# A change to a kernel

A Trainium2 kernel in raw Bass. Each change is traced through the code before it is run; then its result is given, and at the end why.

## The inputs

The reference program's inputs, by name, type and shape:

~~~text
L0_attn_X: float32 [32, 256, 128]
L0_attn_Wq: float32 [128, 1024]
L0_attn_bq: float32 [1024]
L0_attn_Wk: float32 [128, 1024]
L0_attn_Wv: float32 [128, 1024]
L0_attn_Wproj: float32 [1024, 128]
L0_attn_bproj: float32 [128]
L0_attn_Wr: float32 [128, 160]
L0_attn_br: float32 [160]
L0_attn_b_nd: float32 [10, 128]
L0_ffn_router_w: float32 [8, 128]
L0_ffn_w1: float32 [8, 512, 128]
L0_ffn_b1: float32 [8, 512]
L0_ffn_w2: float32 [8, 128, 512]
L0_ffn_b2: float32 [8, 128]
~~~

## The kernel

This version passes the check below. Parts that the changes do not touch are left out, as marked.

~~~python
from contextlib import ExitStack
import concourse.bass as bass
from concourse import mybir
ALU = mybir.AluOpType
ACT = mybir.ActivationFunctionType
AX_X = mybir.AxisListType.X
F32 = mybir.dt.float32
F32R = mybir.dt.float32r
U32 = mybir.dt.uint32
I32 = mybir.dt.int32
P = 128
BANK = 512
NEG = -1.0e9
BIG = 3.0e38
EPS = 1e-5
def at(start, size):
    return slice(start, start + size) if isinstance(start, int) else bass.ds(start, size)
def here(i, h, heads, start):
    return heads if h >= 0 else not isinstance(i, int) or i > start
def wait_from(engine, semaphore, value):
    if not isinstance(value, int) or value > 0:
        engine.wait_ge(semaphore, value)
def wait_apart(engine, semaphore, value, met):
    if isinstance(value, int):
        wait_from(engine, semaphore, value)
    else:
        value = engine.to_reg(value)
        engine.wait_ge(met, 1)
        engine.wait_ge(semaphore, value)
def build(nc, X, Wq, bq, Wk, Wv, Wproj, bproj, Wr, br, b_nd, router_w, w1, b1, w2, b2, out):
    B, T, E = X.shape
    NB, WIN = b_nd.shape
    H = Wr.shape[1] // NB
    DQ = Wq.shape[1] // H
    NX, FF, _ = w1.shape
    TILES = B * T // P
    PAIRS = H // 2
    FC = FF // P
    BLOCKS = B * T // BANK
    PER = BANK // P
    TOP = 2
    PLACES = (TOP * B * T - NX) // BANK + NX
    HALF = B // 2
    GROUPS = H // PER
    RS = 3 * PER * NB
    SCALE = 1.0 / float(DQ) ** 0.5
    QB = 4
    assert E == P and WIN == P and T == 2 * P and 2 * DQ == P and FC == 4 and NX == 8 and H == 16
    ctx = ExitStack()
    with ctx:
        top = [((nc.sbuf_base + 31) // 32) * 32]
        def sb(name, shape, dt=F32):
            size = 4
            for n in shape[1:]:
                size *= n
            t = nc.alloc_sbuf_tensor_at(name, shape, dt, offset=top[0])
            top[0] += (size + 31) // 32 * 32
            return t
        def sem(name):
            return ctx.enter_context(nc.semaphore(name))
        acc = sb("acc", [P, TILES, E])
        xnT = sb("xnT", [P, B * T])
        wm_hi = sb("wm_hi", [P, H, P], F32R)
        wm_lo = sb("wm_lo", [P, H, P], F32R)
        wr_hi = sb("wr_hi", [P, GROUPS * RS], F32R)
        wr_lo = sb("wr_lo", [P, GROUPS * RS], F32R)
        basis = sb("basis", [RS, BANK], F32R)
# ... lines 68 to 151 left out
        val = sb("val", [P, 2, H * DQ])
        br_rep = sb("br_rep", [NB, H, P])
        gst = sb("gst", [P, 2, BANK])
        xg_hi = sb("xg_hi", [P, T], F32R)
        xg_lo = sb("xg_lo", [P, T], F32R)
        xq_hi = sb("xq_hi", [P, 2 * T], F32R)
        xq_lo = sb("xq_lo", [P, 2 * T], F32R)
        r_hi = sb("r_hi", [RS, BANK], F32R)
        rT = sb("rT", [RS, 2, BANK], F32R)
        qry = sb("qry", [P, QB, P])
        qry_hi = sb("qry_hi", [P, QB, P], F32R)
        qry_lo = sb("qry_lo", [P, QB, P], F32R)
# ... lines 164 to 174 left out
        gbias = sb("gbias", [P, H * P])
        assert top[0] - H * P * 4 - PER * TOP * 4 - (TOP + 1) * PER * E * 4 >= experts_end
        assert top[0] <= nc.sbuf_usable_end, top[0]
        ps = ctx.enter_context(nc.psum_tensor("ps", [P, 8, BANK], F32))
        ROW = 2 * P
        skew = nc.dram_tensor("skew", [2 * H * P * ROW], F32)
        xn_d = nc.dram_tensor("xn_d", [B * T, E], F32)
        x_place = nc.dram_tensor("x_place", [PLACES * BANK, E], F32)
        y_place = nc.dram_tensor("y_place", [PLACES * BANK, E], F32)
        w1_d = nc.dram_tensor("w1_d", [NX, P, ROW1], F32)
        w2_d = nc.dram_tensor("w2_d", [NX, P, ROW2], F32)
        def skew_rows(tile, head, count, first, size, pitch):
            return bass.AP(skew, (tile * H + head) * P * ROW + first,
                           [[pitch, P], [P * ROW, count], [1, size]])
# ... lines 189 to 250 left out
        val_made = sem("val_made")
        g_staged = sem("g_staged")
        r_high = sem("r_high")
        r_made = sem("r_made")
        skew_out = [sem(f"skew_out{n}") for n in range(2)]
        skew_in = [sem(f"skew_in{u}") for u in range(2 * GROUPS)]
        q_psum = sem("q_psum")
        q_made = sem("q_made")
        q_low = sem("q_low")
# ... lines 260 to 271 left out
        PREP = [("w2", NX, False), ("small", 5, False), ("wq", 2, False), ("wk", 2, False),
                ("brev", 1, False), ("qbias", 2, False), ("wm", 4, True), ("w1", NX, True)]
        FIRST, SPLITS_BEFORE = {}, []
        n = s = 0
        for name, count, split in PREP:
# ... lines 277 to 281 left out
        PREP_GROUPS, PREP_SPLITS = n, s
        RING = 4
        XT_BANK, LGT_BANK, LG_BANK = (4, 5), 6, 7
        H_BANK, Y_BANK, XB_BANK = (0, 1, 2, 3), (4, 5), (6, 7)
        Q_BANK, S_BANK, PT_BANK, HEAD_BANK, MISC_BANK, OUT_BANK = (0, 1), (2, 3), 4, 5, 6, 7
        UNITS = [(0, "v", 0, 0, 0), (1, "v", 0, 1, 0), (2, "g", 3, 0, 0), (3, "g", 3, 1, 0), (4, "v", 1, 0, 0),
                 (5, "v", 1, 1, 0), (8, "r", 0, 0, 1), (9, "r", 1, 0, 1), (10, "g", 0, 0, 1), (11, "g", 0, 1, 1),
                 (12, "g", 1, 0, 1), (13, "g", 1, 1, 1), (14, "g", 2, 0, 1), (15, "g", 2, 1, 1)]
        START = [("r", k, 0) for k in range(2)] + [("g", g, t) for g in range(GROUPS - 1) for t in range(2)]
        LAG = 6
        LAST_OWN = 6
        G_UNITS = 2 * GROUPS
        def wm_heads(w, k):
            a = 8 * (k // 2)
            return w[:, a:a + 8, :].rearrange("p (n two) e -> p two n e", two=2)[:, k % 2, :, :]
        def bank4(g):
            return ps[:, g % RING, :].rearrange("p (n e) -> p n e", n=4)
# ... lines 299 to 333 left out
            def keep_rows(k, u):
                wait_apart(sp, xn_made, k + 1, w2_in)
                sp.dma_start(xn_v[:, at(PER * k, PER), :], xn[:, u, :, :]).then_inc(xn_out[u], 16)
# ... lines 337 to 350 left out
            def write_unit(k, g, t):
                wait_apart(sp, g_staged, k + 1, filled)
                sp.dma_start(skew_rows(t, PER * g, PER, 0, P, ROW),
                             gst[:, t, :].rearrange("p (h j) -> p h j", h=PER)
                             ).then_inc(skew_out[t], 16)
            def read_unit(i, g, t):
                wait_apart(sp, skew_out[t], (i * GROUPS + g + 1) * 16, filled)
                wait_apart(sp, logit_made, i * H + PER * (g + 1) - H, filled)
                if t == 0:
                    dst, src = extra[:, PER * g:PER * g + PER, 0:P], skew_rows(0, PER * g, PER, P - 1, P, ROW - 1)
                else:
                    dst, src = extra[:, PER * g:PER * g + PER, P:3 * P], skew_rows(1, PER * g, PER, -1, 2 * P, ROW - 1)
                sp.dma_start(dst, src).then_inc(skew_in[2 * g + t], 16)
            def positions(i, groups):
                last = None
                for g in groups:
                    for t in range(2):
                        wait_apart(sp, skew_in[2 * g + t], i * 16, filled)
                        write_unit(i * G_UNITS + 2 * g + t, g, t)
                        if last:
                            read_unit(i, *last)
                        last = (g, t)
                read_unit(i, *last)
            def fetch_rows(i):
                wait_apart(sp, spread, i * (PER * TOP * 16), filled)
                sp.dma_start(xrow[:, :, :], xn_v[:, at(PER * i, PER), :]).then_inc(xrow_in, 16)
            def spread_body(i):
                positions(i, [GROUPS - 1])
                fetch_rows(i)
                positions(i + 1, range(GROUPS - 1))
# ... lines 381 to 389 left out
            def first_weights(b, u, k):
                wait_apart(sp, hid_made, (b - 1) * FC, filled)
                e = sp.value_load(owner[0:1, at(b, 1)], min_val=0, max_val=NX - 1)
                sp.dma_start(w1b[:, u, :].bitcast(F32), w1_d[bass.ds(e, 1), :, :].rearrange("a p c -> p (a c)")
                             ).then_inc(w1b_in[u], 16)
            def second_weights(b, u, k):
                wait_apart(sp, y_made, b - 1, filled)
                e = sp.value_load(owner[0:1, at(b, 1)], min_val=0, max_val=NX - 1)
                sp.dma_start(w2b[:, u, :], w2_d[bass.ds(e, 1), :, :].rearrange("a p c -> p (a c)")
                             ).then_inc(w2b_in[u], 16)
            xp_v = x_place[:, :].rearrange("(u p) e -> p u e", p=P)
            yp_v = y_place[:, :].rearrange("(u p) e -> p u e", p=P)
            def block_rows(b, u, k):
                wait_apart(sp, xb_psum, b - 1, filled)
                sp.dma_start(placed[:, u, :, :], xp_v[:, at(PER * b, PER), :]).then_inc(rows_in[u], 16)
            def block_out(b, u, k):
                wait_apart(sp, y_made, b + 1, filled)
                sp.dma_start(yp_v[:, at(PER * b, PER), :], yrow[:, u, :, :]).then_inc(y_out[u], 16)
            def experts(b, u, k):
                second_weights(b, u, k)
                if not isinstance(b, int) or b + 1 < PLACES:
                    first_weights(b + 1, 1 - u, None)
                if not isinstance(b, int) or b + 2 < PLACES:
                    block_rows(b + 2, u, None)
                if not isinstance(b, int) or b > 0:
                    block_out(b - 1, 1 - u, None)
# ... lines 416 to 429 left out
            def store(n):
                sp.wait_ge(added, TOP * (n + 1))
                wait_apart(sp, attn_added, n + HALF + 1, filled)
                sp.dma_start(out_v[:, at(PER * n, PER), :], acc[:, at(PER * n, PER), :]).then_inc(out_done, 16)
# ... lines 434 to 445 left out
        def _(pool):
# ... lines 447 to 481 left out
            def split(i, hi, lo, made):
                nc.gpsimd.tensor_copy(hi, xnT[:, at(i * T, T)]).then_inc(made, 1)
                wait_apart(pool, made, 2 * i + 1, const_made)
                nc.gpsimd.tensor_tensor(lo, xnT[:, at(i * T, T)], hi.bitcast(F32), ALU.subtract).then_inc(made, 1)
            def split_q(i):
                half = at((i % 2) * T, T)
                split(i, xq_hi[:, half], xq_lo[:, half], xq_made)
            table_x = x_place[:, :]
            table_y = y_place[:, :]
            def move_row(i, n):
                t, k = n // TOP, n % TOP
                index = bass.IndirectOffsetOnAxis(at_now[:, t, k:k + 1], 0)
                if i is FORTH:
                    nc.gpsimd.indirect_dma_start(table_x, index, xrow[:, t, :], None).then_inc(spread, 16)
                else:
                    nc.gpsimd.indirect_dma_start(yget[:, t, k, :], None, table_y, index).then_inc(fetched, 16)
            def sequence(i, way, start, heads=True, more=True):
                for j in range(H if heads else LAG):
                    h = j - 2
                    if here(i, h, heads, start):
                        wait_apart(pool, inv_made, i * H + h + 1, const_made)
                        nc.gpsimd.tensor_scalar(prob[:, h % 4, 0:P], prob[:, h % 4, 0:P], inv[:, h % 4, 0:1], 1.0,
                                                ALU.mult, ALU.mult).then_inc(norm_made, 1)
                        nc.gpsimd.tensor_scalar(prob[:, h % 4, P:], prob[:, h % 4, P:], inv[:, h % 4, 1:2], 1.0,
                                                ALU.mult, ALU.mult).then_inc(norm_made, 1)
                    if j == 2 and more:
                        wait_apart(pool, s_psum, i * H, const_made)
                        split_q(i + 1)
                    if j == 6 and more:
                        wait_apart(pool, misc_psum, len(START) + i * len(UNITS) + LAST_OWN, const_made)
                        split(i + 1, xg_hi[:, :], xg_lo[:, :], xg_made)
                    if j == 8 and heads:
                        if way is FORTH:
                            wait_apart(pool, spread, i * (PER * TOP * 16), const_made)
                            first_tile = i * PER
                        else:
                            wait_apart(pool, added, TOP * (i - HALF), const_made)
                            first_tile = (i - HALF) * PER
                        nc.gpsimd.tensor_copy(at_now[:, :, :], place[:, at(first_tile, PER), :]).then_inc(at_made, 1)
                        if way is FORTH:
                            wait_apart(pool, xrow_in, (i + 1) * 16, const_made)
                        wait_apart(pool, at_made, i + 1, const_made)
                    if j >= 8 and heads:
                        move_row(way, j - 8)
            FORTH, BACK = "forth", "back"
# ... lines 527 to 539 left out
        def _(act):
            def prep_copy(g, dst, src, scale=1.0):
                act.wait_ge(prep_made, g + 1)
                nc.scalar.activation(dst, src, ACT.Copy, scale=scale).then_inc(prep_high, 1)
            def bank(g, parts=P, cols=BANK):
                return ps[0:parts, g % RING, 0:cols]
            g = FIRST["w2"]
# ... lines 547 to 561 left out
            for k in range(4):
                prep_copy(FIRST["wm"] + k, wm_heads(wm_hi, k), bank4(FIRST["wm"] + k), -SCALE)
            act.wait_ge(var_ready, 1)
            nc.scalar.activation(std[:, :], var[:, :], ACT.Sqrt).then_inc(std_ready, 1)
            for k in range(2):
                act.wait_ge(xnT_psum, k + 1)
                nc.scalar.copy(xnT[:, k * BANK:(k + 1) * BANK], ps[:, XT_BANK[k % 2], :]).then_inc(xnT_made, 1)
            with act.Fori(1, BLOCKS // 2) as kk:
                for u in range(2):
                    act.wait_ge(xnT_psum, 2 * kk + (u + 1))
                    nc.scalar.copy(xnT[:, at((2 * kk + u) * BANK, BANK)],
                                   ps[:, XT_BANK[u], :]).then_inc(xnT_made, 1)
            for u in range(2):
                act.wait_ge(xn_out[u], BLOCKS // 2 * 16)
            for e in range(NX):
                prep_copy(FIRST["w1"] + e, w1s[:, e, 0:FF], bank(FIRST["w1"] + e))
            act.wait_ge(route, 1)
            nc.scalar.activation(ex[:, :], m2[:, :], ACT.Exp).then_inc(route_exp, 1)
            for k in range(GROUPS):
                act.wait_ge(gb_psum, k + 1)
                nc.scalar.copy(gbias[:, k * BANK:(k + 1) * BANK], ps[:, k % 4, :]).then_inc(gb_made, 1)
            def values(count, half, tile):
                act.wait_ge(misc_psum, count + 1)
                nc.scalar.copy(val[:, tile, half * BANK:(half + 1) * BANK], ps[:, MISC_BANK, :]).then_inc(val_made, 1)
            def queries(i, h):
                act.wait_ge(q_psum, i * H + h + 1)
                wait_from(act, s_psum, i * H + h - QB + 1)
                for a, dst in enumerate((qry, qry_hi)):
                    ins = nc.scalar.activation(dst[:, h % QB, :], ps[:, Q_BANK[h % 2], a * P:(a + 1) * P],
                                               ACT.Identity, bias=qbias[:, h % 2, h // 2:h // 2 + 1])
                ins.then_inc(q_made, 1)
            def weights(count, before):
                act.wait_ge(misc_psum, count + 1)
                wait_from(act, r_made, before)
                nc.scalar.copy(r_hi[:, :], ps[0:RS, MISC_BANK, :]).then_inc(r_high, 1)
            def sequence(i, start, heads=True, more=True):
                for j in range(H if heads else LAG):
                    if heads and (j + 1 < H or more):
                        queries(i if j + 1 < H else i + 1, (j + 1) % H)
                    for n, (slot, kind, half, tile, ahead) in enumerate(UNITS):
                        if slot == j and kind == "v" and heads and (more or not ahead):
                            wait_from(act, head_psum, (i + ahead - 1) * PAIRS + (half + 1) * PAIRS // 2)
                            values(len(START) + i * len(UNITS) + n, half, tile)
                        if slot == j and kind == "r" and heads and more:
                            weights(len(START) + i * len(UNITS) + n, (i + 1) * 2 + half)
                    h = j - 1
                    if here(i, h, heads, start):
                        act.wait_ge(logit_made, i * H + h + 1)
                        wait_from(act, pT_psum, i * H + h - 3)
                        for t, (a, b) in enumerate(((0, P), (P, 3 * P))):
                            nc.scalar.activation(prob[:, h % 4, a:b], logit[:, h % 2, a:b], ACT.Exp, scale=-1.0,
                                                 bias=low[:, h % 2, t:t + 1],
                                                 accum_out=total[:, h % 4, t:t + 1]).then_inc(prob_made, 1)
                    h = j - 4
                    if here(i, h, heads, start) and h % 2:
                        pair = h // 2
                        act.wait_ge(head_psum, i * PAIRS + (pair + 1))
                        wait_from(act, out_psum, i * PAIRS + (pair - 1))
                        nc.scalar.copy(headT[:, pair % 2, :], ps[:, HEAD_BANK, 0:T]).then_inc(head_made, 1)
            def experts(b, u, k):
                if not isinstance(b, int) or b + 1 < PLACES:
                    high_part(b + 1, 1 - u)
                for c in range(FC):
                    if c == 0:
                        wait_from(act, y_psum, b - 1)
                        act.wait_ge(w1b_in[u], 16 * k + 16)
                    act.wait_ge(hid_psum, b * FC + c + 1)
                    nc.scalar.activation(hid[:, u, c, :], ps[:, H_BANK[c], :], ACT.Gelu,
                                         bias=w1b[:, u, 2 * FF + c:2 * FF + c + 1].bitcast(F32)).then_inc(hid_made, 1)
            def high_part(b, u):
                act.wait_ge(xb_psum, b + 1)
                wait_from(act, hid_psum, (b - 1) * FC)
                nc.scalar.copy(xb_hi[:, u, :], ps[:, XB_BANK[u], :]).then_inc(xb_high, 1)
            for s0 in (0, HALF):
                s1 = s0 + HALF
                for k in range(2):
                    weights(s0 * len(UNITS) + k, s0 * 2 + k)
                queries(s0, 0)
                sequence(s0, s0)
                with act.Fori(s0 + 1, s1 - 1) as i:
                    sequence(i, s0)
                sequence(s1 - 1, s0, more=False)
# ... lines 644 to 654 left out
        def _(dve):
            chain = [0]
            def link(ins):
                chain[0] += 1
                ins.then_inc(route_chain, 1)
                dve.wait_ge(route_chain, chain[0])
            GRP = 8
            for q in range(4):
                dve.wait_ge(x_in[q], 16)
                with dve.Fori(2 * q, 2 * q + 2) as s:
                    for n in range(GRP):
                        ins = nc.vector.bn_stats(stats[:, at(GRP * s + n, 1), :].rearrange("p a b -> p (a b)"),
                                                 acc[:, at(GRP * s + n, 1), :].rearrange("p a b -> p (a b)"))
                    ins.then_inc(stats_made, 1)
            dve.wait_ge(stats_made, TILES // GRP)
            mean_e, dev_e, mean_o, dev_o = (stats[:, :, n] for n in (1, 2, 4, 5))
# ... lines 671 to 676 left out
            link(nc.vector.scalar_tensor_tensor(out=var[:, :], in0=var[:, :], scalar=1.0 / E, in1=std[:, :],
                                                op0=ALU.mult, op1=ALU.add))
            nc.vector.tensor_scalar(var[:, :], var[:, :], EPS, None, ALU.add).then_inc(var_ready, 1)
            def low_part(g, dst, hi, src, scale):
                dve.wait_ge(prep_high, g + 1)
                nc.vector.scalar_tensor_tensor(out=dst, in0=src, scalar=scale, in1=hi, op0=ALU.mult,
                                               op1=ALU.subtract).then_inc(prep_low, 1)
# ... lines 684 to 701 left out
            def norm_block(k, u, half):
                wait_from(dve, xnT_psum, k - 1)
                wait_from(dve, xn_out[u], half * 16)
                for n in range(PER):
                    ins = nc.vector.tensor_scalar(
                        xn[:, u, n, :], acc[:, at(PER * k + n, 1), :].rearrange("p a b -> p (a b)"),
                        mean[:, at(PER * k + n, 1)], rstd[:, at(PER * k + n, 1)],
                        ALU.subtract, ALU.mult)
                ins.then_inc(xn_made, 1)
            def logits_T(k):
                dve.wait_ge(lgT_psum, k + 1)
                wait_from(dve, lg_psum, k)
                nc.vector.tensor_copy(lgT[:, :], ps[0:NX, LGT_BANK, :]).then_inc(lgT_made, 1)
            def logits(k):
                dve.wait_ge(lg_psum, k + 1)
                nc.vector.tensor_copy(lg[:, at(PER * k, PER), :],
                                      ps[:, LG_BANK, 0:PER * NX].rearrange("p (t e) -> p t e", t=PER)
                                      ).then_inc(lg_made, 1)
# ... lines 720 to 739 left out
            def over(v):
                return v[:, :].unsqueeze(2).broadcast_to(wide)
# ... lines 742 to 798 left out
            dve.wait_ge(bproj_added, BLOCKS)
            nc.vector.tensor_tensor(wtop[:, :, 1], ex[:, :], wtop[:, :, 0], ALU.mult).then_inc(route, 1)
            dve.wait_ge(route, 2)
            dve.wait_ge(w_stored, 32)
            nc.vector.tensor_copy(br_rep[:, :, :], brT[:, :].unsqueeze(2).broadcast_to([NB, H, P])).then_inc(rep_made, 1)
            def positions(count, i, g, t):
                dve.wait_ge(misc_psum, count + 1)
                wait_from(dve, skew_out[t], (i * GROUPS + g) * 16)
                nc.vector.tensor_tensor(gst[:, t, :], ps[:, MISC_BANK, :], gbias[:, g * BANK:(g + 1) * BANK],
                                        ALU.add).then_inc(g_staged, 1)
            def queries(i, h):
                dve.wait_ge(q_made, i * H + h + 1)
                nc.vector.scalar_tensor_tensor(out=qry_lo[:, h % QB, :], in0=ps[:, Q_BANK[h % 2], P:T],
                                               scalar=qbias[:, h % 2, h // 2:h // 2 + 1],
                                               in1=qry_hi[:, h % QB, :].bitcast(F32),
                                               op0=ALU.add, op1=ALU.subtract).then_inc(q_low, 1)
            def weights(count, before, k):
                dve.wait_ge(misc_psum, count + 1)
                dve.wait_ge(r_high, before + 1)
                nc.vector.scalar_tensor_tensor(out=rT[:, k, :], in0=r_hi[:, :].bitcast(F32), scalar=minus_low[0:RS, :],
                                               in1=ps[0:RS, MISC_BANK, :], op0=ALU.mult, op1=ALU.add
                                               ).then_inc(r_made, 1)
            dve.wait_ge(gb_made, GROUPS)
            dve.wait_ge(mask_made, 2)
            def sequence(i, start, heads=True, more=True):
                for j in range(H if heads else LAG):
                    for n, (slot, kind, g, t, ahead) in enumerate(UNITS):
                        if slot == j and kind == "g" and heads and (more or not ahead):
                            positions(len(START) + i * len(UNITS) + n, i + ahead, g, t)
                        if slot == j and kind == "r" and heads and more:
                            weights(len(START) + i * len(UNITS) + n, (i + 1) * 2 + g, g)
                    h = j - 2
                    if here(i, h, heads, start):
                        dve.wait_ge(prob_made, 2 * (i * H + h + 1))
                        wait_from(dve, norm_made, 2 * (i * H + h - 3))
                        nc.vector.reciprocal(inv[:, h % 4, :], total[:, h % 4, :]).then_inc(inv_made, 1)
                    h = j - 1
                    if here(i, h, heads, start):
                        wait_apart(dve, s_psum, i * H + h + 1, const_made)
                        wait_apart(dve, prob_made, 2 * (i * H + h - 1), const_made)
                        if h >= 0 and h % PER == 0:
                            wait_apart(dve, skew_in[2 * (h // PER)], (i + 1) * 16, const_made)
                            dve.wait_ge(skew_in[2 * (h // PER) + 1], (i + 1) * 16)
                        for t, (a, b) in enumerate(((0, P), (P, 3 * P))):
                            ins = nc.vector.tensor_tensor_reduce(
                                out=logit[:, h % 2, a:b], in0=ps[:, S_BANK[h % 2], a:b], in1=extra[:, h % H, a:b],
                                scale=1.0, scalar=BIG, op0=ALU.add, op1=ALU.min, accum_out=low[:, h % 2, t:t + 1])
                        ins.then_inc(logit_made, 1)
                    if heads and (j + 1 < H or more):
                        queries(i if j + 1 < H else i + 1, (j + 1) % H)
                    h = j - 3
                    if here(i, h, heads, start):
                        dve.wait_ge(pT_psum, i * H + h + 1)
                        wait_from(dve, head_psum, i * PAIRS + (h // 2 - 1))
                        nc.vector.tensor_copy(probT[:, h % 4, :], ps[:, PT_BANK, 0:3 * P]).then_inc(pT_made, 1)
                    if j == LAG - 1 and here(i, -1, heads, start):
                        dve.wait_ge(out_psum, i * PAIRS)
                        x = acc[:, at(2 * (i - 1), 2), :]
                        nc.vector.tensor_tensor(x, ps[:, OUT_BANK, 0:2 * E].rearrange("p (t e) -> p t e", t=2), x,
                                                ALU.add).then_inc(attn_added, 1)
                    if j in (LAG, LAG + 2) and start == HALF and here(i, -1, heads, start):
                        add_rows(i - HALF - 1, (j - LAG) // 2)
            def add_rows(n, k):
                if k == 0:
                    wait_from(dve, fetched, (n + 1) * (PER * TOP * 16))
                    dve.wait_ge(attn_added, n + HALF + 1)
                else:
                    dve.wait_ge(added, TOP * n + 1)
                for t in range(PER):
                    x = acc[:, at(PER * n + t, 1), :].rearrange("p a b -> p (a b)")
                    ins = nc.vector.scalar_tensor_tensor(out=x, in0=yget[:, t, k, :],
                                                         scalar=wtop[:, at(PER * n + t, 1), k], in1=x,
                                                         op0=ALU.mult, op1=ALU.add)
                ins.then_inc(added, 1)
            def low_x(b, u):
                dve.wait_ge(xb_high, b + 1)
                wait_from(dve, hid_psum, (b - 1) * FC)
                nc.vector.tensor_tensor(xb_lo[:, u, :], ps[:, XB_BANK[u], :], xb_hi[:, u, :].bitcast(F32),
                                        ALU.subtract).then_inc(xb_low, 1)
            def block_y(b, u, k):
                dve.wait_ge(y_psum, b + 1)
                wait_from(dve, y_out[u], k * 16)
                nc.vector.tensor_tensor(yrow[:, u, :, :], ps[:, Y_BANK[u], :].rearrange("p (t e) -> p t e", t=PER),
                                        w2b[:, u, FF:ROW2].unsqueeze(1).broadcast_to([P, PER, E]),
                                        ALU.add).then_inc(y_made, 1)
            def experts(b, u, k):
                if not isinstance(b, int) or b + 1 < PLACES:
                    low_x(b + 1, 1 - u)
                if not isinstance(b, int) or b > 0:
                    block_y(b - 1, 1 - u, k if u == 1 else k - 1)
            for s0 in (0, HALF):
                s1 = s0 + HALF
                for n, (kind, g, t) in enumerate(START):
                    if kind == "g":
                        positions(s0 * len(UNITS) + n, s0, g, t)
                    else:
                        weights(s0 * len(UNITS) + n, s0 * 2 + g, g)
                queries(s0, 0)
                sequence(s0, s0)
                with dve.Fori(s0 + 1, s1 - 1) as i:
                    sequence(i, s0)
                sequence(s1 - 1, s0, more=False)
# ... lines 901 to 914 left out
        def _(pe):
            def room(g):
                if g >= RING:
                    pe.wait_ge(prep_high, g - RING + 1)
                    done = SPLITS_BEFORE[g - RING + 1]
                    if done:
                        pe.wait_ge(prep_low, done)
                return g % RING
            pe.wait_ge(const_made, 4)
            pe.wait_ge(w2_in, 16)
            for e in range(NX):
                b = room(FIRST["w2"] + e)
                for c in range(FC):
                    mm = nc.tensor.transpose(ps[:, b, c * P:(c + 1) * P], stage[:, FC * e + c, :], ident[:, :])
                mm.then_inc(prep_made, 1)
            pe.wait_ge(small_in, 112)
            for k, (src, rows, cols) in enumerate(((rw_r, NX, E), (b_r, NB, WIN), (b1_r, NX * FC, P), (bq_r, PAIRS, P),
                                                   (br_r, H, NB))):
                b = room(FIRST["small"] + k)
                nc.tensor.transpose(ps[0:cols, b, 0:rows], src[:, :], ident[0:rows, 0:rows]).then_inc(prep_made, 1)
            pe.wait_ge(attn_in, 80)
            for w, src in (("wq", wq_r), ("wk", wk_r)):
# ... lines 937 to 961 left out
            def turn(k, u):
                pe.wait_ge(xn_made, k + 1)
                wait_from(pe, xnT_made, k - 1)
                for n in range(PER):
                    mm = nc.tensor.transpose(ps[:, XT_BANK[u], n * P:(n + 1) * P], xn[:, u, n, :], ident[:, :])
                mm.then_inc(xnT_psum, 1)
            def router(k):
                pe.wait_ge(xnT_made, k + 1)
                wait_from(pe, lgT_made, k)
                nc.tensor.matmul(ps[0:NX, LGT_BANK, :], rwT[:, :], xnT[:, at(k * BANK, BANK)],
                                 start=True, stop=True).then_inc(lgT_psum, 1)
            def router_back(k):
                wait_apart(pe, lgT_made, k + 1, const_made)
                wait_apart(pe, lg_made, k, const_made)
                for n in range(PER):
                    mm = nc.tensor.transpose(ps[:, LG_BANK, n * NX:(n + 1) * NX], lgT[:, n * P:(n + 1) * P],
                                             ident[0:NX, 0:NX])
                mm.then_inc(lg_psum, 1)
# ... lines 980 to 983 left out
            def router_pair(kk):
                for u in range(2):
                    router_back(2 * kk + (u - 2))
                    turn(2 * kk + u, u)
                    router(2 * kk + (u - 1))
# ... lines 989 to 1002 left out
            def product(dst, parts, start=True, stop=True):
                (a_hi, a_lo), (b_hi, b_lo) = parts
                nc.tensor.matmul(dst, a_hi, b_hi, start=start, stop=False)
                nc.tensor.matmul(dst, a_hi, b_lo, start=False, stop=False)
                return nc.tensor.matmul(dst, a_lo, b_hi, start=False, stop=stop)
# ... lines 1008 to 1012 left out
            def turn_x(b, u, k):
                pe.wait_ge(rows_in[u], 16 * k + 16)
                wait_from(pe, xb_low, b - 1)
                for t in range(PER):
                    mm = nc.tensor.transpose(ps[:, XB_BANK[u], t * P:(t + 1) * P], placed[:, u, t, :], ident[:, :])
                mm.then_inc(xb_psum, 1)
            def expert_in(b, u, k):
                pe.wait_ge(w1b_in[u], 16 * k + 16)
                pe.wait_ge(xb_low, b + 1)
                for c in range(FC):
                    wait_from(pe, hid_made, (b - 1) * FC + c + 1)
                    f = slice(c * P, (c + 1) * P)
                    product(ps[:, H_BANK[c], :], ((w1b[:, u, f], w1b[:, u, FF + c * P:FF + (c + 1) * P]),
                                                  (xb_hi[:, u, :], xb_lo[:, u, :]))).then_inc(hid_psum, 1)
            def expert_out(b, u, k):
                pe.wait_ge(hid_made, (b + 1) * FC)
                pe.wait_ge(w2b_in[u], 16 * k + 16)
                wait_from(pe, y_made, b - 1)
                for t in range(PER):
                    for c in range(FC):
                        mm = nc.tensor.matmul(ps[:, Y_BANK[u], t * P:(t + 1) * P], hid[:, u, c, t * P:(t + 1) * P],
                                              w2b[:, u, c * P:(c + 1) * P], start=(c == 0), stop=(c == FC - 1))
                mm.then_inc(y_psum, 1)
            def experts(b, u, k):
                if not isinstance(b, int) or b + 1 < PLACES:
                    turn_x(b + 1, 1 - u, k + 1 if u == 1 else k)
                expert_in(b, u, k)
                if not isinstance(b, int) or b > 0:
                    expert_out(b - 1, 1 - u, k if u == 1 else k - 1)
            pe.wait_ge(rep_made, 1)
            for k in range(GROUPS):
                for n in range(PER):
                    mm = nc.tensor.matmul(ps[:, k % 4, n * P:(n + 1) * P], br_rep[:, PER * k + n, :], brev[:, :],
                                          start=True, stop=True)
                mm.then_inc(gb_psum, 1)
            pe.wait_ge(gb_made, GROUPS)
            pe.wait_ge(wv_split, 2)
            pe.wait_ge(wr_split, 2)
            pe.wait_ge(basis_in, 3 * PER * 16)
            def unit(kind, n, tile, seq, values, weights, positions):
                wait_from(pe, val_made, values)
                wait_from(pe, r_made, weights)
                wait_from(pe, g_staged, positions)
                if kind == "v":
                    rows, cols = slice(tile * P, (tile + 1) * P), slice(n * BANK, (n + 1) * BANK)
                    mm = product(ps[:, MISC_BANK, :], ((xg_hi[:, rows], xg_lo[:, rows]),
                                                       (wv_hi[:, cols], wv_lo[:, cols])))
                elif kind == "r":
                    for k in range(2):
                        cols = slice((2 * n + k) * RS, (2 * n + k + 1) * RS)
                        mm = product(ps[0:RS, MISC_BANK, k * T:(k + 1) * T], ((wr_hi[:, cols], wr_lo[:, cols]),
                                                                              (xg_hi[:, :], xg_lo[:, :])))
                else:
                    a = n % 2 * T + tile * P
                    mm = nc.tensor.matmul(ps[:, MISC_BANK, :], rT[:, n // 2, a:a + P], basis[:, :],
                                          start=True, stop=True)
                mm.then_inc(misc_psum, 1)
            def queries(i, h):
                wait_from(pe, q_made, i * H + h - 1)
                wait_from(pe, q_low, i * H + h - 1)
                x = at((i % 2) * T, T)
                product(ps[:, Q_BANK[h % 2], 0:T], ((wm_hi[:, h, :], wm_lo[:, h, :]),
                                                    (xq_hi[:, x], xq_lo[:, x]))).then_inc(q_psum, 1)
            def sequence(i, start, heads=True, more=True):
                n_v, n_r, n_g = 0, 2, len(START) - 2
                for j in range(H if heads else LAG):
                    if heads and (j + 1 < H or more):
                        if j + 1 == H:
                            pe.wait_ge(xq_made, 2 * i + 4)
                        queries(i if j + 1 < H else i + 1, (j + 1) % H)
                    for n, (slot, kind, k, t, ahead) in enumerate(UNITS):
                        if slot == j and heads and (more or not ahead):
                            if n == LAST_OWN:
                                pe.wait_ge(xg_made, 2 * i + 4)
                            unit(kind, k, t, i + ahead, i * 4 + n_v, i * 2 + n_r, i * G_UNITS + n_g)
                            n_v, n_r, n_g = n_v + (kind == "v"), n_r + (kind == "r"), n_g + (kind == "g")
                    h = j - 1
                    if here(i, h, heads, start):
                        pe.wait_ge(q_low, i * H + h + 1)
                        wait_from(pe, logit_made, i * H + h - 1)
                        x0 = i * T if h >= 0 else (i - 1) * T
# ... lines 1094 to 1096 left out
                        product(ps[:, S_BANK[h % 2], P:3 * P], ((qry_hi[:, h % QB, :], qry_lo[:, h % QB, :]),
                                                                (xq_hi[:, x], xq_lo[:, x]))).then_inc(s_psum, 1)
                    h = j - 3
                    if here(i, h, heads, start):
                        pe.wait_ge(norm_made, 2 * (i * H + h + 1))
                        wait_from(pe, pT_made, i * H + h)
                        for n in range(3):
                            mm = nc.tensor.transpose(ps[:, PT_BANK, n * P:(n + 1) * P],
                                                     prob[:, h % 4, n * P:(n + 1) * P], ident[:, :])
                        mm.then_inc(pT_psum, 1)
                    h = j - 4
                    if here(i, h, heads, start) and h % 2:
                        pair = h // 2
                        if pair == 0:
                            pe.wait_ge(val_made, 4 * i + 2)
                        if pair == PAIRS // 2:
                            pe.wait_ge(val_made, 4 * i + 4)
                        pe.wait_ge(pT_made, i * H + h + 1)
                        wait_from(pe, head_made, i * PAIRS + pair)
                        for s in range(2):
                            q = slice(0, T) if s == 0 else slice(P, T)
                            p = slice(0, T) if s == 0 else slice(T, 3 * P)
                            for n in range(2):
                                hh = h - 1 + n
                                v = hh % H * DQ
                                mm = nc.tensor.matmul(ps[DQ * n:DQ * n + DQ, HEAD_BANK, q],
                                                      val[:, s, v:v + DQ], probT[:, hh % 4, p],
                                                      start=(s == 0), stop=(s == 1), skip_group_check=True)
                        mm.then_inc(head_psum, 1)
                    h = j - 5
                    if here(i, h, heads, start) and h % 2:
                        pair = h // 2
                        pe.wait_ge(head_made, i * PAIRS + (pair + 1))
                        if pair == 0:
                            wait_from(pe, attn_added, i)
                        for t in range(2):
                            mm = nc.tensor.matmul(ps[:, OUT_BANK, t * E:(t + 1) * E],
                                                  headT[:, pair % 2, t * P:(t + 1) * P], wproj[:, pair % PAIRS, :],
                                                  start=(pair == 0 and t == 0), stop=(pair == -1),
                                                  skip_group_check=True)
                        mm.then_inc(out_psum, 1)
            for s0 in (0, HALF):
                s1 = s0 + HALF
                pe.wait_ge(xg_made, 2 * s0 + 2)
                for n, (kind, k, t) in enumerate(START):
                    unit(kind, k, t, s0, s0 * 4, s0 * 2 + min(n, 2), s0 * G_UNITS + max(n - 2, 0))
                pe.wait_ge(xq_made, 2 * s0 + 2)
                queries(s0, 0)
                sequence(s0, s0)
# ... lines 1146 to 1159 left out
_INS = ['L0_attn_X', 'L0_attn_Wq', 'L0_attn_bq', 'L0_attn_Wk', 'L0_attn_Wv', 'L0_attn_Wproj', 'L0_attn_bproj',
        'L0_attn_Wr', 'L0_attn_br', 'L0_attn_b_nd', 'L0_ffn_router_w', 'L0_ffn_w1', 'L0_ffn_b1', 'L0_ffn_w2', 'L0_ffn_b2']
_OUTS = [((32, 256, 128), 'float32')]
def kernel(**inputs):
# ... lines 1164 to 1169 left out
    for name in _INS:
        a = _np.ascontiguousarray(inputs[name])
        arrays[f"in_{name}_dram"] = a
        args.append(nc.dram_tensor(f"in_{name}_dram", a.shape, _mybir.dt.from_np(a.dtype), kind="ExternalInput").ap())
    for i, (shape, dtype) in enumerate(_OUTS):
        dt = _mybir.dt.from_np(_np.dtype(dtype))
        args.append(nc.dram_tensor(f"out_{i}_dram", shape, dt, kind="ExternalOutput").ap())
# ... lines 1177 to 1181 left out
~~~

## The check

Each version is built for the chip and then run in the instruction-level simulator with its race detector on. The run must end, and the outputs must be finite and agree with the reference within bounds. A version can fail by a data race, a semaphore race, a deadlock, NaN or inf, wrong values, a read of memory that it has not written, or a refusal by the build. The simulator fills memory that was never written with NaN and refuses most reads of bytes that still belong to an earlier tile.

## Change 1, to the kernel above

~~~diff
--- before.py
+++ after.py
@@ -283,7 +283,7 @@
         RING = 4
         XT_BANK, LGT_BANK, LG_BANK = (4, 5), 6, 7
         H_BANK, Y_BANK, XB_BANK = (0, 1, 2, 3), (4, 5), (6, 7)
-        Q_BANK, S_BANK, PT_BANK, HEAD_BANK, MISC_BANK, OUT_BANK = (0, 1), (2, 3), 4, 5, 6, 7
+        Q_BANK, S_BANK, PT_BANK, HEAD_BANK, MISC_BANK, OUT_BANK = 0, (2, 3), 4, 5, (1, 6), 7
         UNITS = [(0, "v", 0, 0, 0), (1, "v", 0, 1, 0), (2, "g", 3, 0, 0), (3, "g", 3, 1, 0), (4, "v", 1, 0, 0),
                  (5, "v", 1, 1, 0), (8, "r", 0, 0, 1), (9, "r", 1, 0, 1), (10, "g", 0, 0, 1), (11, "g", 0, 1, 1),
                  (12, "g", 1, 0, 1), (13, "g", 1, 1, 1), (14, "g", 2, 0, 1), (15, "g", 2, 1, 1)]
@@ -580,30 +580,31 @@
             for k in range(GROUPS):
                 act.wait_ge(gb_psum, k + 1)
                 nc.scalar.copy(gbias[:, k * BANK:(k + 1) * BANK], ps[:, k % 4, :]).then_inc(gb_made, 1)
-            def values(count, half, tile):
+            def values(count, u, half, tile):
                 act.wait_ge(misc_psum, count + 1)
-                nc.scalar.copy(val[:, tile, half * BANK:(half + 1) * BANK], ps[:, MISC_BANK, :]).then_inc(val_made, 1)
+                nc.scalar.copy(val[:, tile, half * BANK:(half + 1) * BANK], ps[:, MISC_BANK[u], :]).then_inc(val_made, 1)
             def queries(i, h):
-                act.wait_ge(q_psum, i * H + h + 1)
+                act.wait_ge(q_psum, i * PAIRS + h // 2 + 1)
                 wait_from(act, s_psum, i * H + h - QB + 1)
                 for a, dst in enumerate((qry, qry_hi)):
-                    ins = nc.scalar.activation(dst[:, h % QB, :], ps[:, Q_BANK[h % 2], a * P:(a + 1) * P],
+                    ins = nc.scalar.activation(dst[:, h % QB, :], ps[:, Q_BANK, h % 2 * T + a * P:h % 2 * T + (a + 1) * P],
                                                ACT.Identity, bias=qbias[:, h % 2, h // 2:h // 2 + 1])
                 ins.then_inc(q_made, 1)
-            def weights(count, before):
+            def weights(count, u, before):
                 act.wait_ge(misc_psum, count + 1)
                 wait_from(act, r_made, before)
-                nc.scalar.copy(r_hi[:, :], ps[0:RS, MISC_BANK, :]).then_inc(r_high, 1)
+                nc.scalar.copy(r_hi[:, :], ps[0:RS, MISC_BANK[u], :]).then_inc(r_high, 1)
             def sequence(i, start, heads=True, more=True):
                 for j in range(H if heads else LAG):
-                    if heads and (j + 1 < H or more):
-                        queries(i if j + 1 < H else i + 1, (j + 1) % H)
+                    if heads and j % 2 == 0 and (j + 2 < H or more):
+                        for h in range(j + 2, j + 4):
+                            queries(i if h < H else i + 1, h % H)
                     for n, (slot, kind, half, tile, ahead) in enumerate(UNITS):
                         if slot == j and kind == "v" and heads and (more or not ahead):
                             wait_from(act, head_psum, (i + ahead - 1) * PAIRS + (half + 1) * PAIRS // 2)
-                            values(len(START) + i * len(UNITS) + n, half, tile)
+                            values(len(START) + i * len(UNITS) + n, n % 2, half, tile)
                         if slot == j and kind == "r" and heads and more:
-                            weights(len(START) + i * len(UNITS) + n, (i + 1) * 2 + half)
+                            weights(len(START) + i * len(UNITS) + n, n % 2, (i + 1) * 2 + half)
                     h = j - 1
                     if here(i, h, heads, start):
                         act.wait_ge(logit_made, i * H + h + 1)
@@ -635,8 +636,9 @@
             for s0 in (0, HALF):
                 s1 = s0 + HALF
                 for k in range(2):
-                    weights(s0 * len(UNITS) + k, s0 * 2 + k)
+                    weights(s0 * len(UNITS) + k, k % 2, s0 * 2 + k)
                 queries(s0, 0)
+                queries(s0, 1)
                 sequence(s0, s0)
                 with act.Fori(s0 + 1, s1 - 1) as i:
                     sequence(i, s0)
@@ -801,32 +803,27 @@
             dve.wait_ge(route, 2)
             dve.wait_ge(w_stored, 32)
             nc.vector.tensor_copy(br_rep[:, :, :], brT[:, :].unsqueeze(2).broadcast_to([NB, H, P])).then_inc(rep_made, 1)
-            def positions(count, i, g, t):
+            def positions(count, u, i, g, t):
                 dve.wait_ge(misc_psum, count + 1)
                 wait_from(dve, skew_out[t], (i * GROUPS + g) * 16)
-                nc.vector.tensor_tensor(gst[:, t, :], ps[:, MISC_BANK, :], gbias[:, g * BANK:(g + 1) * BANK],
+                nc.vector.tensor_tensor(gst[:, t, :], ps[:, MISC_BANK[u], :], gbias[:, g * BANK:(g + 1) * BANK],
                                         ALU.add).then_inc(g_staged, 1)
             def queries(i, h):
-                dve.wait_ge(q_made, i * H + h + 1)
-                nc.vector.scalar_tensor_tensor(out=qry_lo[:, h % QB, :], in0=ps[:, Q_BANK[h % 2], P:T],
+                dve.wait_ge(q_made, i * H + (h // 2 * 2 + 2))
+                nc.vector.scalar_tensor_tensor(out=qry_lo[:, h % QB, :], in0=ps[:, Q_BANK, h % 2 * T + P:(h % 2 + 1) * T],
                                                scalar=qbias[:, h % 2, h // 2:h // 2 + 1],
                                                in1=qry_hi[:, h % QB, :].bitcast(F32),
                                                op0=ALU.add, op1=ALU.subtract).then_inc(q_low, 1)
-            def weights(count, before, k):
+            def weights(count, u, before, k):
                 dve.wait_ge(misc_psum, count + 1)
                 dve.wait_ge(r_high, before + 1)
                 nc.vector.scalar_tensor_tensor(out=rT[:, k, :], in0=r_hi[:, :].bitcast(F32), scalar=minus_low[0:RS, :],
-                                               in1=ps[0:RS, MISC_BANK, :], op0=ALU.mult, op1=ALU.add
+                                               in1=ps[0:RS, MISC_BANK[u], :], op0=ALU.mult, op1=ALU.add
                                                ).then_inc(r_made, 1)
             dve.wait_ge(gb_made, GROUPS)
             dve.wait_ge(mask_made, 2)
             def sequence(i, start, heads=True, more=True):
                 for j in range(H if heads else LAG):
-                    for n, (slot, kind, g, t, ahead) in enumerate(UNITS):
-                        if slot == j and kind == "g" and heads and (more or not ahead):
-                            positions(len(START) + i * len(UNITS) + n, i + ahead, g, t)
-                        if slot == j and kind == "r" and heads and more:
-                            weights(len(START) + i * len(UNITS) + n, (i + 1) * 2 + g, g)
                     h = j - 2
                     if here(i, h, heads, start):
                         dve.wait_ge(prob_made, 2 * (i * H + h + 1))
@@ -844,8 +841,14 @@
                                 out=logit[:, h % 2, a:b], in0=ps[:, S_BANK[h % 2], a:b], in1=extra[:, h % H, a:b],
                                 scale=1.0, scalar=BIG, op0=ALU.add, op1=ALU.min, accum_out=low[:, h % 2, t:t + 1])
                         ins.then_inc(logit_made, 1)
-                    if heads and (j + 1 < H or more):
-                        queries(i if j + 1 < H else i + 1, (j + 1) % H)
+                    if heads and j % 2 == 1 and (j + 1 < H or more):
+                        for h in range(j + 1, j + 3):
+                            queries(i if h < H else i + 1, h % H)
+                    for n, (slot, kind, g, t, ahead) in enumerate(UNITS):
+                        if slot == j and kind == "g" and heads and (more or not ahead):
+                            positions(len(START) + i * len(UNITS) + n, n % 2, i + ahead, g, t)
+                        if slot == j and kind == "r" and heads and more:
+                            weights(len(START) + i * len(UNITS) + n, n % 2, (i + 1) * 2 + g, g)
                     h = j - 3
                     if here(i, h, heads, start):
                         dve.wait_ge(pT_psum, i * H + h + 1)
@@ -890,10 +893,11 @@
                 s1 = s0 + HALF
                 for n, (kind, g, t) in enumerate(START):
                     if kind == "g":
-                        positions(s0 * len(UNITS) + n, s0, g, t)
+                        positions(s0 * len(UNITS) + n, n % 2, s0, g, t)
                     else:
-                        weights(s0 * len(UNITS) + n, s0 * 2 + g, g)
+                        weights(s0 * len(UNITS) + n, n % 2, s0 * 2 + g, g)
                 queries(s0, 0)
+                queries(s0, 1)
                 sequence(s0, s0)
                 with dve.Fori(s0 + 1, s1 - 1) as i:
                     sequence(i, s0)
@@ -1049,43 +1053,44 @@
             pe.wait_ge(wv_split, 2)
             pe.wait_ge(wr_split, 2)
             pe.wait_ge(basis_in, 3 * PER * 16)
-            def unit(kind, n, tile, seq, values, weights, positions):
+            def unit(u, kind, n, tile, seq, values, weights, positions):
                 wait_from(pe, val_made, values)
                 wait_from(pe, r_made, weights)
                 wait_from(pe, g_staged, positions)
                 if kind == "v":
                     rows, cols = slice(tile * P, (tile + 1) * P), slice(n * BANK, (n + 1) * BANK)
-                    mm = product(ps[:, MISC_BANK, :], ((xg_hi[:, rows], xg_lo[:, rows]),
+                    mm = product(ps[:, MISC_BANK[u], :], ((xg_hi[:, rows], xg_lo[:, rows]),
                                                        (wv_hi[:, cols], wv_lo[:, cols])))
                 elif kind == "r":
                     for k in range(2):
                         cols = slice((2 * n + k) * RS, (2 * n + k + 1) * RS)
-                        mm = product(ps[0:RS, MISC_BANK, k * T:(k + 1) * T], ((wr_hi[:, cols], wr_lo[:, cols]),
+                        mm = product(ps[0:RS, MISC_BANK[u], k * T:(k + 1) * T], ((wr_hi[:, cols], wr_lo[:, cols]),
                                                                               (xg_hi[:, :], xg_lo[:, :])))
                 else:
                     a = n % 2 * T + tile * P
-                    mm = nc.tensor.matmul(ps[:, MISC_BANK, :], rT[:, n // 2, a:a + P], basis[:, :],
+                    mm = nc.tensor.matmul(ps[:, MISC_BANK[u], :], rT[:, n // 2, a:a + P], basis[:, :],
                                           start=True, stop=True)
                 mm.then_inc(misc_psum, 1)
             def queries(i, h):
-                wait_from(pe, q_made, i * H + h - 1)
-                wait_from(pe, q_low, i * H + h - 1)
+                wait_from(pe, q_low, i * H + h)
                 x = at((i % 2) * T, T)
-                product(ps[:, Q_BANK[h % 2], 0:T], ((wm_hi[:, h, :], wm_lo[:, h, :]),
-                                                    (xq_hi[:, x], xq_lo[:, x]))).then_inc(q_psum, 1)
+                for n in range(2):
+                    mm = product(ps[:, Q_BANK, n * T:(n + 1) * T], ((wm_hi[:, h + n, :], wm_lo[:, h + n, :]),
+                                                                    (xq_hi[:, x], xq_lo[:, x])))
+                mm.then_inc(q_psum, 1)
             def sequence(i, start, heads=True, more=True):
-                n_v, n_r, n_g = 0, 2, len(START) - 2
                 for j in range(H if heads else LAG):
-                    if heads and (j + 1 < H or more):
-                        if j + 1 == H:
+                    if heads and j % 2 == 0 and (j + 2 < H or more):
+                        if j + 2 == H:
                             pe.wait_ge(xq_made, 2 * i + 4)
-                        queries(i if j + 1 < H else i + 1, (j + 1) % H)
+                        queries(i if j + 2 < H else i + 1, (j + 2) % H)
                     for n, (slot, kind, k, t, ahead) in enumerate(UNITS):
                         if slot == j and heads and (more or not ahead):
                             if n == LAST_OWN:
                                 pe.wait_ge(xg_made, 2 * i + 4)
-                            unit(kind, k, t, i + ahead, i * 4 + n_v, i * 2 + n_r, i * G_UNITS + n_g)
-                            n_v, n_r, n_g = n_v + (kind == "v"), n_r + (kind == "r"), n_g + (kind == "g")
+                            done = [x[1] for x in UNITS[:max(n - 1, 0)]]
+                            unit(n % 2, kind, k, t, i + ahead, i * 4 + done.count("v"), i * 2 + 2 + done.count("r"),
+                                 i * G_UNITS + len(START) - 2 + done.count("g") - (n == 0))
                     h = j - 1
                     if here(i, h, heads, start):
                         pe.wait_ge(q_low, i * H + h + 1)
@@ -1139,7 +1144,8 @@
                 s1 = s0 + HALF
                 pe.wait_ge(xg_made, 2 * s0 + 2)
                 for n, (kind, k, t) in enumerate(START):
-                    unit(kind, k, t, s0, s0 * 4, s0 * 2 + min(n, 2), s0 * G_UNITS + max(n - 2, 0))
+                    done = [x[0] for x in START[:max(n - 1, 0)]]
+                    unit(n % 2, kind, k, t, s0, s0 * 4, s0 * 2 + done.count("r"), s0 * G_UNITS + done.count("g"))
                 pe.wait_ge(xq_made, 2 * s0 + 2)
                 queries(s0, 0)
                 sequence(s0, s0)
~~~

### Trace

1. Hunks in order.
- Banks: `Q_BANK` becomes the single bank 0; `MISC_BANK` becomes (1, 6).
- ACT `values`, `weights`: read `MISC_BANK[u]`. ACT `queries`: waits `q_psum` per pair, reads bank 0 at `h % 2 * T + a * P`.
- ACT `sequence` and start: two queries at even j (heads j+2, j+3); `queries(s0, 1)` added.
- DVE `positions`, `weights`: read `MISC_BANK[u]`. DVE `queries`: waits `q_made` for the whole pair.
- DVE `sequence` and start: two queries at odd j (heads j+1, j+2); units move after the logits and queries; `queries(s0, 1)` added.
- PE `unit`: writes `MISC_BANK[u]`. PE `queries`: two heads per call, one `q_psum` increment, `q_made` wait dropped.
- PE `sequence` and START loop: unit waits now count units up to n-2 (`done`) instead of n-1.

2. Bank 0 writes. T = 256, so heads h and h+1 fill columns 0:256 and 256:512, inside the bank. Does the second `start=True` spoil the first product? The Trainium skill, "PSUM — Partial Sum Buffer", states that such a matmul clears written-bits, not data. The first product's three matmuls are issued before it and nothing adds to them later, so both halves are right.

3. Bank 0 exclusion. `q_psum` counts: start 1 (s0=0), then j=0..12 give heads 2..15, and j=14 gives heads 0,1 of i+1: 8 = PAIRS per sequence. ACT for head 2, i=0 waits 0+1+1 = 2, which matches. DVE for heads 2,3 waits `q_made` ≥ 4, so both ACT reads come first. PE at j=2 (h=4) waits `q_low` ≥ 4, so DVE's reads of heads 2,3 are done, and these imply `q_made` ≥ 4. The dropped wait is therefore covered. At j=14, `queries(i+1, 0)` waits `q_low` ≥ (i+1)·16, all heads of i.

4. Slots of `qry`, `qry_hi`, `qry_lo` (QB = 4). ACT for heads 4,5 at j=2 waits `s_psum` ≥ 1 and ≥ 2, heads 0 and 1 scored. PE scores head 0 at j=1 and head 1 at j=2, after `queries(i, 4)`. Is there a cycle? The score of head 1 at PE j=2 waits `logit_made` ≥ i·H+0, long met, and unit n=2 before it waits `val_made` ≥ 4i+1, which ACT makes at j=0. Neither depends on ACT's j=2, so there is no cycle. DVE's write of `qry_lo` slot h%4 follows `q_made` for the pair, which follows the `s_psum` wait.

5. Cycle check on the DVE move. PE j=2 needs `q_low` ≥ 4 from DVE j=1. DVE j=1 first takes the logit of head 0 (`s_psum` from PE j=1, needing `q_low` ≥ 1), then heads 2,3, needing ACT j=0. All of these come from earlier steps. At j=3 the score of head 2 needs `q_low` ≥ 3, given at DVE j=1. No deadlock appears here.

6. MISC bank reuse. len(START) = 8 and len(UNITS) = 14 are both even, so parity alternates across sequences. A unit needs unit n-2 evacuated.
- START n=2 (bank 1): `done` = ["r"], waits `r_made` ≥ 1, so n=0 is read.
- START n=3 (bank 6): `done` = r, r, so `r_made` ≥ 2.
- UNITS n=0 (bank 1), i=0: `g_staged` ≥ 6+0-1 = 5, the START n=6 unit. Correct.
- n=1: `g_staged` ≥ 6, START n=7.
- n=2: `val_made` ≥ 1. n=4: `done` = v,v,g, `g_staged` ≥ 7, unit n=2.
- i=1, n=0: 8+6-1 = 13, which is unit n=12 of i=0 (6+2+5).
Bank reuse holds on these trips.

7. The old waits also carried data dependencies: a "g" unit reads `rT[:, n // 2, a:a + P]`, written by DVE `weights` as `rT[:, k, :]`.
- START n=2 is g=0: reads `rT[:, 0]`, waits `r_made` ≥ 1. Covered.
- START n=6 is g=2: reads `rT[:, 1]`, waits ≥ 2. Covered.
- UNITS n=8 is (10, "g", 0, 0): `done` = UNITS[:7] holds one "r", so it waits 2i+3. The r units n=6 and n=7 give 2i+3 (k=0) and 2i+4 (k=1). It reads `rT[:, 0]`. Covered.
- n=9 waits 2i+4; n=12 (g=2) reads `rT[:, 1]` with 2i+4 met.
- n=2,3 (g=3) read `rT[:, 1]` of the current sequence and wait 2i+2.
No early read of `rT` follows.

8. Overwrite of `rT`. DVE `weights` for n=6 waits `misc_psum` ≥ count+1. The Trainium skill, "TensorE: Matmul & The Clock Gate", states that matmuls start and end in program order, so earlier g units have finished reading. `r_hi`: ACT waits `r_made` ≥ `before` before rewriting it, unchanged.

9. ACT against DVE on a MISC bank. For r units DVE waits `r_high` ≥ before+1, after ACT's read. An ACT `values` read of unit n follows PE's write, which followed the evacuation of n-2 on the same bank. A reader of n-1 is on the other bank. No two engines meet.

10. Pool's `split(i + 1, xg...)` waits `misc_psum` ≥ 8+14i+6, units 0..5 done; counts are unchanged. `split_q(i + 1)` at j=2 waits `s_psum` ≥ i·H and writes half (i+1)%2. PE now needs `xq_made` ≥ 2i+4 at j=14 instead of j=15, and pool makes it at j=2, after `inv_made` for head 0. The wait sits before the read.

11. `gst` and `skew` with DVE positions now after the logit. The logit at j = h+1, h%4 == 0, waits `skew_in`. For g=3 this is j=13, with units staged at j=2,3. For g=0 of i+1 it is j=1, with staging at j=10,11 of i. `read_unit(i, g, t)` waits `logit_made` ≥ i·H+4(g+1)-H. For (i+1, 2, 0) that is head 11 of i, made at j=12. DVE at j=15 stages (2,1) after `skew_out[1]` for (1,1), whose write follows SP's read of (0,1), needing logits to head 3. No wait points forward.

12. Bank 1 at phase boundaries. Bank 1 was Q_BANK[1] and is also `H_BANK[1]` and a `gbias` bank. At s0=0 `pe.wait_ge(gb_made, GROUPS)` precedes the first unit. At s0=HALF, START n=0 now writes bank 1 and n=1 writes bank 6. Its waits: `val_made` ≥ 64, all four values of i=15; `g_staged` ≥ 128, where the total is 6 + 15·8 + 2 = 128. START n=1 waits `r_made` ≥ 32 against a total of 2+15·2 = 32, with bank 6's earlier attention readers done. With `more=False` only n=0..5 run, an even count, and `misc_psum` reaches 8+210+6 = 224 = 16·14.

13. The ordering between the expert phase (banks 0-3, 4-7) and attention lies in left-out lines after `sequence(s0, s0)` on each engine; whether bank 1 is guarded there is not visible and is not guessed.

14. Last sequence queries: j=14 is skipped on PE and ACT, j=15 on DVE. `q_psum` reaches 128 = 16·8 and `q_low` 256. Then `queries(16, 0)` waits `q_low` ≥ 256, and ACT waits `q_psum` ≥ 129, which that call gives.

15. Semaphore ambiguity. `q_psum`, `misc_psum`, `q_made`, `q_low` each keep one incrementing engine, and the DMA semaphores are untouched. New operands are fp32 PSUM reads by ACT and DVE, one PSUM input each, element aligned.

16. Weighing. No printed line leads to a fault. The riskiest new access is UNITS n=8 reading `rT[:, 0]` under the loosened count, closed by `wait_from(pe, r_made, weights)` at 2i+3. The next is bank 0's rewrite, closed by `wait_from(pe, q_low, i * H + h)`. The residual risk is the unseen expert boundary on bank 1. The forecast is a pass.

Verdict before the run: it passes the check (chance of passing: 77 in 100).

### Result

The version passed the check.

## Why change 1 passed

A near version failed with a data race:

~~~text
PsumBankConflict: PSUM bank conflict (core 0): Activation READ(ps) and the earlier PE WRITE(ps) both use PSUM bank 0, partitions 0-31, and nothing orders them: the earlier instruction is PE instruction #304 and engine Activation is only synchronized with PE instructions through #301.
Prior Instruction I-6463 :  PE Matmult out=[dt.float32@ps_set+256:[[4096, 128], [1, 256]]] in=[dt.float32r@xq_hi_137_set:[[512, 128], [1, 256]], dt.float32r@wm_lo_52_set+128:[[2048, 128], [1, 128]]] start_tensor_calc=False stop_tensor_calc=True tile_size=(128, 128) tile_position=(0, 0)  update:S[q_psum]++1
[cut]
~~~

From that version to this one (the hunks that bear on the fault; 4 others are left out):

~~~diff
--- before.py
+++ after.py
@@ -585,5 +585,5 @@
                 nc.scalar.copy(val[:, tile, half * BANK:(half + 1) * BANK], ps[:, MISC_BANK[u], :]).then_inc(val_made, 1)
             def queries(i, h):
-                act.wait_ge(q_psum, i * H + h + 1)
+                act.wait_ge(q_psum, i * PAIRS + h // 2 + 1)
                 wait_from(act, s_psum, i * H + h - QB + 1)
                 for a, dst in enumerate((qry, qry_hi)):
@@ -597,6 +597,7 @@
             def sequence(i, start, heads=True, more=True):
                 for j in range(H if heads else LAG):
-                    if heads and (j + 1 < H or more):
-                        queries(i if j + 1 < H else i + 1, (j + 1) % H)
+                    if heads and j % 2 == 0 and (j + 2 < H or more):
+                        for h in range(j + 2, j + 4):
+                            queries(i if h < H else i + 1, h % H)
                     for n, (slot, kind, half, tile, ahead) in enumerate(UNITS):
                         if slot == j and kind == "v" and heads and (more or not ahead):
@@ -808,5 +810,5 @@
                                         ALU.add).then_inc(g_staged, 1)
             def queries(i, h):
-                dve.wait_ge(q_made, i * H + h + 1)
+                dve.wait_ge(q_made, i * H + (h // 2 * 2 + 2))
                 nc.vector.scalar_tensor_tensor(out=qry_lo[:, h % QB, :], in0=ps[:, Q_BANK, h % 2 * T + P:(h % 2 + 1) * T],
                                                scalar=qbias[:, h % 2, h // 2:h // 2 + 1],
@@ -1070,15 +1073,16 @@
                 mm.then_inc(misc_psum, 1)
             def queries(i, h):
-                wait_from(pe, q_made, i * H + h - 1)
-                wait_from(pe, q_low, i * H + h - 1)
+                wait_from(pe, q_low, i * H + h)
                 x = at((i % 2) * T, T)
-                product(ps[:, Q_BANK, h % 2 * T:(h % 2 + 1) * T], ((wm_hi[:, h, :], wm_lo[:, h, :]),
-                                                    (xq_hi[:, x], xq_lo[:, x]))).then_inc(q_psum, 1)
+                for n in range(2):
+                    mm = product(ps[:, Q_BANK, n * T:(n + 1) * T], ((wm_hi[:, h + n, :], wm_lo[:, h + n, :]),
+                                                                    (xq_hi[:, x], xq_lo[:, x])))
+                mm.then_inc(q_psum, 1)
             def sequence(i, start, heads=True, more=True):
                 for j in range(H if heads else LAG):
-                    if heads and (j + 1 < H or more):
-                        if j + 1 == H:
+                    if heads and j % 2 == 0 and (j + 2 < H or more):
+                        if j + 2 == H:
                             pe.wait_ge(xq_made, 2 * i + 4)
-                        queries(i if j + 1 < H else i + 1, (j + 1) % H)
+                        queries(i if j + 2 < H else i + 1, (j + 2) % H)
                     for n, (slot, kind, k, t, ahead) in enumerate(UNITS):
                         if slot == j and heads and (more or not ahead):
~~~

The weakest place is `Q_BANK`, now the single bank 0 holding two heads in two column halves. The rule is in the message and in the Trainium skill, "PSUM — Partial Sum Buffer": two engines in one bank and quadrant collide even on different columns, so they must be ordered by bank.

The near version still wrote one head per call into `h % 2 * T:(h % 2 + 1) * T` and raised `q_psum` per head. ACT's `act.wait_ge(q_psum, i * H + h + 1)` for head 0 covered three matmuls, while PE went on to head 1 in the other half. The message fits: I-6463 writes at `ps_set+256`, and ACT is synchronized through #301, three short of #304. Its operand `wm_lo_52_set+128` is head 1, and head 1's own read would have waited for this matmul's `q_psum` increment, so the unordered read is head 0's. The original kernel was protected by `Q_BANK[h % 2]`, two banks.

The passing version makes the engines take turns on the whole bank. PE writes both heads before one `mm.then_inc(q_psum, 1)`, and ACT waits `i * PAIRS + h // 2 + 1`. DVE waits `q_made` at `i * H + (h // 2 * 2 + 2)`, after both ACT heads. PE rewrites only after `wait_from(pe, q_low, i * H + h)`, which for h=2 is both DVE reads of heads 0 and 1. The chip was not run.

The trace in hindsight. Step 3 decided it: the per-pair `q_psum` count, DVE's pair wait and PE's `q_low` wait keep the three engines apart in bank 0. The values 128, 32, 224, 129 and 256 recount correctly. Step 16 ranked the `rT` read above bank 0; the near run failed on bank 0. Step 13 rested on left-out lines, and step 4 did not see the left-out reader of `qry`. The pass settles both doubts for the simulator only.

To carry over. When two alternating PSUM banks are folded into two column halves of one bank, check that each engine's wait covers the previous engine's accesses to both halves, writer to reader, reader to reader and reader back to writer.
